# A change to a kernel

A Trainium2 kernel in raw Bass. Each change is traced through the code before it is run; then its result is given, and at the end why.

## The inputs

From the reference program:

~~~python
kernel_name = 'mk_gnn_preln_d2_gnn_r32_90ac50'
~~~

The reference program's inputs, by name, type and shape:

~~~text
x: float32 [3125, 128]
src: int32 [50000]
dst: int32 [50000]
L0_gnn_W1: float32 [256, 256]
L0_gnn_b1: float32 [256]
L0_gnn_W2: float32 [512, 128]
L0_gnn_b2: float32 [128]
L1_gnn_W_l0: float32 [256, 128]
L1_gnn_b_l0: float32 [256]
L1_gnn_W_r0: float32 [256, 128]
L1_gnn_W_l1: float32 [256, 256]
L1_gnn_b_l1: float32 [256]
L1_gnn_W_r1: float32 [256, 256]
L1_gnn_W_lin1: float32 [256, 256]
L1_gnn_b_lin1: float32 [256]
L1_gnn_W_lin2: float32 [128, 256]
L1_gnn_b_lin2: float32 [128]
~~~

## The kernel

This version passes the check below. Parts that the changes do not touch are left out, as marked.

~~~python
from contextlib import ExitStack
import concourse.bass as bass
from concourse import mybir
F32 = mybir.dt.float32
F16 = mybir.dt.float16
I32 = mybir.dt.int32
ALU = mybir.AluOpType
ACT = mybir.ActivationFunctionType
AX = mybir.AxisListType.X
ds = bass.ds
N = 3125
E = 50000
D = 128
H = 256
P = 125
S = N // P
ER = 125
EC = E // ER
WD = 5
NWIN = N // WD
KEY = 128
WKEY = WD * S * KEY
CAP = 128
GW = 4
QG = NWIN // P
DIV_M, DIV_S = 4195, 19
C = 500
NFULL = N // C
NCH = NFULL + 1
BANK = 512
NW = 14
HALVES = {True: ((0, 2), (2, 4)), False: ((0, 1),)}
LN_SCALE = 4096.0
# ... lines 34 to 39 stand in the diff
def width(full):
    return C if full else N - NFULL * C
def sage_program(nc, x, src, dst, W1, b1, W2, b2, Wl0, bl0, Wr0, Wl1, bl1, Wr1, Wa, ba, Wb, bb, out):
    ctx = ExitStack()
    with ctx:
        def sb(name, cols, dt=F32):
            return ctx.enter_context(nc.sbuf_tensor(name, [128, cols], dt))
        sems = {}
        def sem(name):
            if name not in sems:
                sems[name] = ctx.enter_context(nc.semaphore(name))
            return sems[name]
        def over(t, at, cols, dt):
            n = cols * (2 if dt == F16 else 4) // 2
            v = t[:, at // 2:at // 2 + n]
            return v if dt == F16 else v.bitcast(dt)
        key_d = nc.dram_tensor("key_d", [E + ER * 2], F32, kind="Internal").ap()
# ... lines 57 to 60 left out
        hs_d1 = nc.dram_tensor("hs_d1", [N, 2 * D], F16, kind="Internal").ap()
        hs_d2 = nc.dram_tensor("hs_d2", [N, 2 * D], F16, kind="Internal").ap()
        hs_d3 = nc.dram_tensor("hs_d3", [N, 2 * D], F16, kind="Internal").ap()
        hs_d4 = nc.dram_tensor("hs_d4", [N, 2 * H], F16, kind="Internal").ap()
        adj = sb("adj", S * N + 1, F16)
        hs_a = sb("hs_a", S * 2 * D, F16)
        hs_b = sb("hs_b", S * 2 * H, F16)
        wts = sb("wts", 1024)
        invc = sb("invc", C)
        aggT = sb("aggT", 2 * C)
        actT = sb("actT", 2 * C)
        zT = sb("zT", C)
        identf = sb("identf", 128)
        identh = sb("identh", 128, F16)
        st = sb("st", 24)
        iota = sb("iota", P * GW, F16)
        col = sb("col", 40)
        ps = ctx.enter_context(nc.psum_tensor("ps", [128, 8 * BANK], F32))
        def bank(i, cols=BANK, rows=128):
            return ps[0:rows, i * BANK:i * BANK + cols]
        b1c, b2c, bl0c, bl1c, bac, bbc = (col[:, 0:2], col[:, 2:3], col[:, 3:5], col[:, 5:7], col[:, 7:9], col[:, 9:10])
        s3, is3, b3s = col[:, 10:12], col[:, 12:14], col[:, 14:16]
# ... lines 83 to 89 stand in the diff
        bndz = col[:, 26:27]
        mhalf = col[:, 28:32]
        o = [0]
        def lay(cols, dt):
            at = o[0]
            o[0] += (cols * (2 if dt == F16 else 4) + 63) // 64 * 64
            return over(adj, at, cols, dt)
# ... lines 97 to 117 stand in the diff
        iota5 = lay(C, F16)[0:ER]
        zeros = lay(C, F16)[0:ER]
        onesh = lay(128, F16)[0:ER]
        oh = lay(C, F16)[0:ER]
# ... lines 122 to 127 stand in the diff
        by_window = lambda t: t.rearrange("p (v w) -> p v w", w=GW)
        ohp = [by_window(over(hs_b, up + 2560 + 1024 * i, P * GW, F16)) for i in range(4)]
        ohn = [by_window(over(hs_b, up + 6656 + 1024 * i, P * GW, F16)) for i in range(4)]
        iota4 = by_window(iota)
        selfT = over(hs_b, up + 10752, C, F32)
        xin, yc, sqb, x1b = (over(hs_b, up + 2048 * i, 4 * D, F32)[0:P] for i in range(4))
        selfc = over(hs_b, up + 8192, C, F32)
        bns = over(hs_b, up + 10240, 4 * 6, F32)[0:P]
        mv = over(hs_b, up + 10368, 4 * 2, F32)[0:P]
        w4 = over(hs_a, 0, 1792, F32)
        x1in = over(hs_a, 7168, 4 * D, F32)[0:P]
        outb = over(hs_a, 9216, 4 * D, F32)[0:P]
        w1v = wts[:, 0:512].rearrange("p (k o) -> p k o", k=2)
        w2v = wts[:, 512:1024].rearrange("p (k o) -> p k o", k=4)
        ha = hs_a[0:P]
# ... lines 143 to 150 stand in the diff
            return v[:, :, part, :]
        class Link:
            def __init__(self, eng, name, base=0):
                self.eng, self.sem, self.base, self.n = eng, sem(name), base, 0
            def __call__(self, ins):
                self.n += 1
                ins.then_inc(self.sem, 1)
                self.eng.wait_ge(self.sem, self.base + self.n)
        def wait_past(eng, name, value):
            if not isinstance(value, int) or value > 0:
                eng.wait_ge(sem(name), value)
        def chunks(eng, emit):
            emit(0, True)
# ... lines 164 to 195 stand in the diff
            lk(last)
            if in_loop:
                lk.eng.sem_inc(sem(p + "stats_seen"), 1)
            for t in range(T):
                last = nc.vector.bn_aggr(mean_var[:, 2 * t:2 * t + 2], stats[:, 6 * t:6 * t + 6])
            lk(last)
            mv2 = tiles(mean_var[:, 0:2 * T], 2)
            nc.vector.tensor_scalar(out_v, mv2[:, :, 1], 1e-5, LN_SCALE ** -2, ALU.add, ALU.mult).then_inc(sem(p + "var"), 1)
            nc.vector.tensor_tensor(tiles(XC[:, 0:T * D], D), tiles(X[:, 0:T * D], D),
                                    mv2[:, :, 0:1].to_broadcast([P, T, D]), ALU.subtract).then_inc(sem(p + "centred"), 1)
        block = ctx.enter_context(nc.Block())
        h0v = ha.rearrange("p (t k d) -> p t k d", k=2, d=D)
        WN = {"l0": (0, 1, 2), "r0": (256, 1, 2), "l1": (512, 2, 2), "r1": (1024, 2, 2), "a": (1536, 2, 2), "b": (2048, 2, 1)}
        def sp_layers(sp, slow):
            if not slow:
                sp.wait_ge(sem("inverse"), 1)
                with nc.allow_non_contiguous_dma(reason="runs of 5 inverse degrees"):
                    sp.dma_start(inv_d.rearrange("(g q j) -> q g j", q=P, j=WD),
                                 deg.rearrange("q (g j) -> q g j", j=WD)).then_inc(sem("inv_out"), 16)
            else:
                def store_inv(c, full):
                    sp.wait_ge(sem("sd_inv"), c + 1)
                    sp.dma_start(inv_d[ds(c * C, width(full))].rearrange("(o e) -> o e", o=1),
                                 invc[0:1, 0:width(full)]).then_inc(sem("inv_out"), 16)
                    sp.wait_ge(sem("inv_out"), 16 * c + 16)
                    sp.sem_inc(sem("inv_out_seen"), 1)
                chunks(sp, store_inv)
            ninv = NCH if slow else 1
            sp.wait_ge(sem("inv_out"), 16 * ninv)
# ... lines 225 to 237 left out
            sp.wait_ge(sem("n_low"), 1)
# ... lines 239 to 249 left out
            sp.dma_start(wts[:, 0:512], wt_d[:, 0:512]).then_inc(sem("w0_in"), 16)
# ... lines 251 to 255 left out
            def load_x(c, full):
                sp.dma_start(tiles(xin[:, 0:width(full) // P * D], D),
                             x[ds(c * C, width(full)), :].rearrange("(t p) d -> p t d", p=P)).then_inc(sem("p2_x"), 16)
# ... lines 259 to 261 left out
            def step2(c, full, nxt):
# ... lines 263 to 270 left out
                sp.dma_start(x1_d[ds(c * C, width(full)), :].rearrange("(t p) d -> p t d", p=P),
                             tiles(x1b[:, 0:width(full) // P * D], D)).then_inc(sem("p2_x1_out"), 16)
# ... lines 273 to 294 left out
            def step4(c, full, nxt):
# ... lines 296 to 299 left out
                sp.dma_start(out[ds(c * C, width(full)), :].rearrange("(t p) d -> p t d", p=P),
                             tiles(outb[:, 0:width(full) // P * D], D)).then_inc(sem("p4_out"), 16)
# ... lines 302 to 305 left out
        def branch(eng, layers):
            eng.wait_ge(sem("flag"), 1)
# ... lines 308 to 312 left out
        def pool_layers(pool, slow):
# ... lines 314 to 318 left out
            def gathers(ph, hd, w, c):
                with pool.Fori(0, EC) as j:
                    u = c * EC + j
                    pool.wait_ge(sem(f"p{ph}_edge"), 2 * u + 2)
                    pool.sem_inc(sem(f"p{ph}_edge_seen"), 1)
                    pool.indirect_dma_start(gbuf[:, 0:2 * w], None, hd,
                                            bass.IndirectOffsetOnAxis(idx, 0)).then_inc(sem(f"p{ph}_gathered"), 16)
# ... lines 326 to 336 left out
            def rstd2(c, full):
                nt = width(full) // P
                pool.wait_ge(sem("p2_var"), c + 1)
                nc.gpsimd.tensor_tensor(st[0:P, 16:16 + nt], st[0:P, 12:12 + nt], mhalf[0:P, 0:nt], ALU.pow).then_inc(sem("p2_rstd"), 1)
# ... lines 341 to 344 left out
        def dve_slow(dve, ph, c):
            with dve.Fori(0, EC) as j:
# ... lines 347 to 349 left out
                nc.vector.tensor_scalar(oh, iota5, dstrel[:, ds(j, 1)], None, ALU.is_equal).then_inc(sem(f"p{ph}_edge"), 1)
            dve.wait_ge(sem(f"p{ph}_edge"), 2 * EC * (c + 1))
            Link(dve, f"dve_slow{ph}", c)(nc.vector.tensor_scalar(dstrel, dstrel, float(-C), None, ALU.add))
        def pe_slow(pe, ph, c, full, accs, w):
# ... lines 354 to 356 left out
            with pe.Fori(0, EC) as j:
                u = c * EC + j
# ... lines 359 to 369 left out
        def dve_layers(dve, slow):
            if slow:
                dve.wait_ge(sem("slow_consts"), 3)
                dve.sem_inc(sem("p0_edge_used"), 1)
                Link(dve, "dve_s0")(nc.vector.tensor_copy(dstrel, dstf))
                def degrees(c, full):
                    n = width(full)
                    lk = Link(dve, "dve_s1", c)
                    dve_slow(dve, 0, c)
                    dve.wait_ge(sem("p0_agg"), c + 1)
                    wait_past(dve, "inv_out", 16 * c)
                    lk(nc.vector.tensor_scalar(invc[:, 0:n], bank(2, n), 1.0, None, ALU.max))
                    nc.vector.reciprocal(invc[:, 0:n], invc[:, 0:n]).then_inc(sem("sd_inv"), 1)
                chunks(dve, degrees)
            def slow_reset(ph):
                if slow:
                    dve.sem_inc(sem(f"p{ph}_edge_used"), 1)
                    Link(dve, f"dve_s{ph + 1}")(nc.vector.tensor_copy(dstrel, dstf))
            def group(g, slot, full, wait):
# ... lines 389 to 391 left out
                for oh, key in ((ohp[slot], kp), (ohn[slot], kn)):
                    last = nc.vector.tensor_tensor(oh[:, :, 0:nw], iota4[:, :, 0:nw],
                                                   key[:, ds(win, nw)].unsqueeze(1).to_broadcast([128, P, nw]), ALU.is_equal)
# ... lines 395 to 398 left out
                    group(c * S + i, i - 1, full, c * S + i - 3)
            def build_rest(c, full):
                group(c * S + 3, 2, full, c * S)
                with dve.Fori(0, (S - 4) // 3) as h:
# ... lines 403 to 408 stand in the diff
                dve.wait_ge(sem("p1_agg"), c + 1)
                wait_past(dve, "p1_h1", 2 * c)
                nc.vector.tensor_tensor(aggT[:, 0:n], bank(2, n), invc[:, 0:n], ALU.mult).then_inc(sem("p1_agg_out"), 1)
            def self_out(c, full):
# ... lines 413 to 415 left out
                nc.vector.tensor_scalar(selfT[:, 0:n], bank(7, n), b2c, None, ALU.add).then_inc(sem("p1_self"), 1)
            def low(c, full):
                nt = width(full) // P
                dve.wait_ge(sem("p1_high"), c + 1)
                nc.vector.tensor_tensor(hs_write(hbz, c, full, 1, D), tiles(bank(3, nt * D, P), D),
                                        hs_write(hbz, c, full, 0, D), ALU.subtract).then_inc(sem("p1_low"), 1)
            def slow1(c, full):
# ... lines 423 to 425 left out
                low(c, full)
            def step1(c, full, nxt, first=False, second=False):
                if nxt is not None:
                    build_first(c + 1, nxt)
                if not first:
                    agg_out(c - 1, True)
                    if not second:
                        low(c - 2, True)
# ... lines 434 to 436 left out
                    self_out(c - 1, True)
            slow_reset(1)
            if slow:
                chunks(dve, slow1)
# ... lines 441 to 446 stand in the diff
                    step1(c, True, True)
                step1(NFULL - 1, True, False)
                step1(NFULL, False, None)
                agg_out(NFULL, False)
                low(NFULL - 1, True)
                self_out(NFULL, False)
                low(NFULL, False)
            slow_reset(2)
            dve.wait_ge(sem("p1_self_out"), 16 * NCH)
            def step2(c, full):
                n = width(full)
                nt = n // P
                lk = Link(dve, "dve2", 3 * c)
                if slow:
                    dve_slow(dve, 2, c)
                o2 = aggT[:, 0:n]
# ... lines 463 to 465 left out
                nc.vector.scalar_tensor_tensor(o2, ps[:, ds(c * BANK, n)], izs, invc[:, 0:n], ALU.mult, ALU.mult).then_inc(sem("p2_agg_out"), 1)
                dve.wait_ge(sem("p2_agg_out"), c + 1)
                dve.wait_ge(sem("p2_self"), 16 * c + 16)
                nc.vector.tensor_tensor(o2, o2, selfc[:, 0:n], ALU.add).then_inc(sem("p2_sum"), 1)
                bc = lambda a: a.unsqueeze(2).to_broadcast([P, nt, D])
                v = lambda t: tiles(t[:, 0:nt * D], D)
                m, sm, ls = st[0:P, 0:nt], st[0:P, 4:4 + nt], st[0:P, 8:8 + nt]
                y = tiles(bank(7, nt * D, P), D)
                dve.wait_ge(sem("p2_turned"), c + 1)
                lk(nc.vector.tensor_reduce(m, y, AX, ALU.max))
                nc.vector.tensor_tensor(v(yc), y, bc(m), ALU.subtract).then_inc(sem("p2_shifted"), 1)
# ... lines 477 to 479 left out
                nc.vector.tensor_tensor(v(x1b), v(xin), v(yc), ALU.add).then_inc(sem("p2_x_used"), 1)
                dve.wait_ge(sem("p2_exp"), c + 1)
                nc.vector.tensor_reduce(sm, v(sqb), AX, ALU.add).then_inc(sem("p2_expsum"), 1)
                dve.wait_ge(sem("p2_lse"), c + 1)
                dve.wait_ge(sem("p2_x_used"), c + 1)
                nc.vector.tensor_tensor(v(x1b), v(x1b), bc(ls), ALU.subtract).then_inc(sem("p2_x1"), 1)
                dve.wait_ge(sem("p2_x1"), c + 1)
                dve.sem_inc(sem("p2_x1_seen"), 1)
                ln_stats(lk, x1b, yc, nt, bns, mv, st[0:P, 12:12 + nt], "p2_", in_loop=True)
                dve.wait_ge(sem("p2_high"), c + 1)
                nc.vector.tensor_tensor(hs_write(ha, c, full, 1, D), v(sqb), hs_write(ha, c, full, 0, D),
                                        ALU.subtract).then_inc(sem("p2_low"), 1)
# ... lines 492 to 494 left out
            def step3(c, full):
# ... lines 496 to 502 left out
                nc.vector.tensor_tensor(aggT[:, 0:n], bank(2, n), invc[:, 0:n], ALU.mult).then_inc(sem("p3_agg_out"), 1)
                for k, (t0, t1) in enumerate(HALVES[full]):
                    dve.wait_ge(sem("p3_high"), 2 * c + k + 1)
                    nc.vector.tensor_tensor(hs_write(hbz, c, full, 1, H)[:, t0:t1], tiles(bank(6 + k, (t1 - t0) * H, P), H),
                                            hs_write(hbz, c, full, 0, H)[:, t0:t1], ALU.subtract).then_inc(sem("p3_low"), 1)
            chunks(dve, step3)
            slow_reset(4)
            def step4(c, full):
# ... lines 511 to 516 left out
                for h in range(2):
                    dve.wait_ge(sem("p4_agg"), 2 * c + h + 1)
                    nc.vector.tensor_tensor(aggT[:, h * C:h * C + n], bank(h, n), invc[:, 0:n], ALU.mult).then_inc(sem("p4_agg_out"), 1)
# ... lines 520 to 522 left out
                nc.vector.tensor_tensor(outb[:, 0:nt * D], bank(3, nt * D, P), x1in[:, 0:nt * D], ALU.add).then_inc(sem("p4_sum"), 1)
            chunks(dve, step4)
        def act_layers(act, slow):
            def build(c, full, a, b):
                nd = C // S if full else WD
                def group(g, k):
                    act.wait_ge(sem("counted"), g + 1)
                    at = g * (C // S) if full else NFULL * C + (g - NFULL * S) * WD
                    v = adj[0:P, 0:S * N].rearrange("p (t n) -> p t n", n=N)
                    nc.scalar.activation(v[:, :, ds(at, nd)], bank(k, nd * S, P).rearrange("p (d t) -> p t d", t=S),
                                         ACT.Copy).then_inc(sem("evicted"), 1)
# ... lines 534 to 538 left out
            def h0_turned(c, full):
                n = width(full)
                act.wait_ge(sem("p1_own"), c + 1)
                wait_past(act, "p1_h1", 2 * c)
                nc.scalar.activation(aggT[:, C:C + n], bank(6, n), ACT.Copy).then_inc(sem("p1_h0T"), 1)
            def relu(c, full):
                n = width(full)
                wait_past(act, "p1_selfs", c)
                for m in range(2):
                    act.wait_ge(sem("p1_h1"), 2 * c + m + 1)
                    nc.scalar.activation(actT[:, m * C:m * C + n], bank(4 + m, n), ACT.Relu, bias=b1c[:, m:m + 1]).then_inc(sem("p1_relu"), 1)
            def z_out(c, full):
# ... lines 551 to 553 left out
                nc.scalar.activation(zT[:, 0:n], bank(6, n), ACT.Identity, scale=zs).then_inc(sem("p1_zT"), 1)
            def high(c, full):
                nt = width(full) // P
                act.wait_ge(sem("p1_turned"), c + 1)
                nc.scalar.activation(hs_write(hbz, c, full, 0, D), tiles(bank(3, nt * D, P), D), ACT.Copy).then_inc(sem("p1_high"), 1)
            def whole(c, full):
                for part in (h0_turned, relu, z_out, high):
                    part(c, full)
            def step1(c, full, nxt, first=False, second=False):
                if not first:
                    h0_turned(c - 1, True)
                    if not second:
                        high(c - 2, True)
                for part, a, b in ((relu, 0, CUT1), (z_out, CUT1, CUT2), (None, CUT2, S - 1)):
                    if nxt is not None:
                        build(c + 1, nxt, a, b)
                    if part and not first:
                        part(c - 1, True)
# ... lines 572 to 580 stand in the diff
                step1(1, True, True, second=True)
                with act.Fori(2, NFULL - 1) as c:
                    step1(c, True, True)
                step1(NFULL - 1, True, False)
                step1(NFULL, False, None)
                high(NFULL - 1, True)
                whole(NFULL, False)
            def step2(c, full):
# ... lines 589 to 596 left out
                for t in range(nt):
                    last = nc.scalar.activation(sqb[:, t * D:(t + 1) * D], yc[:, t * D:(t + 1) * D], ACT.Relu,
                                                scale=st[0:P, 16 + t:17 + t])
                last.then_inc(sem("p2_relu"), 1)
                act.wait_ge(sem("p2_relu"), c + 1)
                nc.scalar.activation(hs_write(ha, c, full, 0, D), tiles(v(sqb), D), ACT.Copy).then_inc(sem("p2_high"), 1)
            chunks(act, step2)
            act.wait_ge(sem("p2_x1_out"), 16 * NCH)
            def step3(c, full):
# ... lines 606 to 609 left out
                nc.scalar.activation(aggT[:, C:C + n], bank(3, n), ACT.Copy).then_inc(sem("p3_ownT"), 1)
                wait_past(act, "p3_turned", 2 * c)
                for m in range(2):
                    act.wait_ge(sem("p3_h3"), 2 * c + m + 1)
                    nc.scalar.activation(actT[:, m * C:m * C + n], bank(4 + m, n), ACT.Relu, bias=b3s[:, m:m + 1],
                                         scale=s3[:, m:m + 1]).then_inc(sem("p3_relu"), 1)
                for k, (t0, t1) in enumerate(HALVES[full]):
                    act.wait_ge(sem("p3_turned"), 2 * c + k + 1)
                    nc.scalar.activation(hs_write(hbz, c, full, 0, H)[:, t0:t1], tiles(bank(6 + k, (t1 - t0) * H, P), H),
                                         ACT.Copy).then_inc(sem("p3_high"), 1)
            chunks(act, step3)
            h3T = wts[:, 0:2 * C]
            def step4(c, full):
                n = width(full)
                for m in range(2):
# ... lines 625 to 627 left out
                    nc.scalar.activation(h3T[:, m * C:m * C + n], bank(2 + m, n), ACT.Copy).then_inc(sem("p4_ownT"), 1)
                for m in range(2):
                    act.wait_ge(sem("p4_h4"), 2 * c + m + 1)
                    nc.scalar.activation(actT[:, m * C:m * C + n], bank(4 + m, n), ACT.Relu, bias=bl1c[:, m:m + 1]).then_inc(sem("p4_relu"), 1)
                for m in range(2):
                    act.wait_ge(sem("p4_lin1"), 2 * c + m + 1)
                    nc.scalar.activation(aggT[:, m * C:m * C + n], bank(6 + m, n), ACT.Relu, bias=bac[:, m:m + 1]).then_inc(sem("p4_relu2"), 1)
                act.wait_ge(sem("p4_lin2"), c + 1)
                nc.scalar.activation(h3T[:, 0:n], bank(2, n), ACT.Identity, bias=bbc).then_inc(sem("p4_lin2T"), 1)
            chunks(act, step4)
        def pe_layers(pe, slow):
# ... lines 639 to 673 left out
                own(ha, D, 0, 6, c, full).then_inc(sem("p1_own"), 1)
            def hidden1(c, full):
                n = width(full)
                wait_past(pe, "p1_relu", 2 * c)
                pe.wait_ge(sem("p1_h0T"), c + 1)
                pe.wait_ge(sem("p1_agg_out"), c + 1)
                for m in range(2):
                    dense(4 + m, n, [(w1v[:, 0, m * 128:m * 128 + 128], aggT[:, C:C + n]),
                                     (w1v[:, 1, m * 128:m * 128 + 128], aggT[:, 0:n])]).then_inc(sem("p1_h1"), 1)
            def second1(c, full):
                n = width(full)
                pe.wait_ge(sem("p1_relu"), 2 * c + 2)
                dense(6, n, [(w2v[:, 2 + m, :], actT[:, m * C:m * C + n]) for m in range(2)]).then_inc(sem("p1_zm"), 1)
                wait_past(pe, "p1_self", c)
                dense(7, n, [(w2v[:, m, :], actT[:, m * C:m * C + n]) for m in range(2)]).then_inc(sem("p1_selfs"), 1)
# ... lines 689 to 728 left out
            pe.wait_ge(sem("n_low"), 1)
            pe.wait_ge(sem("w1_scaled"), 1)
# ... lines 731 to 796 left out
            def hidden3(c, full):
# ... lines 798 to 801 left out
                for m in range(2):
                    dense(4 + m, n, [(wts[:, 256 + m * 128:384 + m * 128], aggT[:, C:C + n]),
                                     (wts[:, m * 128:m * 128 + 128], aggT[:, 0:n])]).then_inc(sem("p3_h3"), 1)
            def turn3(c, full):
                pe.wait_ge(sem("p3_relu"), 2 * c + 2)
                wait_past(pe, "p3_low", 2 * c)
                for k, (t0, t1) in enumerate(HALVES[full]):
                    for t in range(t0, t1):
                        for m in range(2):
                            at = ((t - t0) * 2 + m) * 128
                            last = nc.tensor.transpose(bank(6 + k, 4 * D, P)[:, at:at + 128],
                                                       actT[:, m * C + t * P:m * C + (t + 1) * P], identf[:])
# ... lines 814 to 820 left out
            h3T = wts[:, 0:2 * C]
            def own4(c, full):
                wait_past(pe, "p4_lin2T", c)
                own(hbz, H, 0, 2, c, full).then_inc(sem("p4_own"), 1)
                wait_past(pe, "p4_sum", c)
                own(hbz, H, 1, 3, c, full).then_inc(sem("p4_own"), 1)
            def hidden4(c, full):
# ... lines 828 to 832 left out
                for m in range(2):
                    o = slice(m * 128, m * 128 + 128)
                    dense(4 + m, n, [(r1v[:, 0, o], h3T[:, 0:n]), (r1v[:, 1, o], h3T[:, C:C + n]),
                                     (l1v[:, 0, o], aggT[:, 0:n]), (l1v[:, 1, o], aggT[:, C:C + n])]).then_inc(sem("p4_h4"), 1)
            def lin1(c, full):
# ... lines 838 to 840 left out
                for m in range(2):
                    o = slice(m * 128, m * 128 + 128)
                    dense(6 + m, n, [(av[:, k, o], actT[:, k * C:k * C + n]) for k in range(2)]).then_inc(sem("p4_lin1"), 1)
            def lin2(c, full):
                n = width(full)
                pe.wait_ge(sem("p4_relu2"), 2 * c + 2)
                dense(2, n, [(bv[:, k, :], aggT[:, k * C:k * C + n]) for k in range(2)]).then_inc(sem("p4_lin2"), 1)
            def turn4(c, full):
                pe.wait_ge(sem("p4_lin2T"), c + 1)
                for t in range(width(full) // P):
                    last = nc.tensor.transpose(bank(3, 4 * D, P)[:, t * D:(t + 1) * D], h3T[:, t * P:(t + 1) * P], identf[:])
                last.then_inc(sem("p4_turned"), 1)
            staged(4, [(fixed(0), hbz, H, 0), (fixed(1), hbz, H, 1)],
# ... lines 854 to 856 left out
                for part in (own4, hidden4, lin1, lin2, turn4):
                    part(NFULL, False)
        @block.sync
# ... lines 860 to 881 stand in the diff
        @block.gpsimd
        def _(pool):
            nc.gpsimd.memset(identf[:], 0.0).then_inc(sem("pool"), 1)
            nc.gpsimd.memset(identh[:], 0.0).then_inc(sem("pool"), 1)
# ... lines 886 to 892 stand in the diff
                nc.gpsimd.affine_select(out=t[:], in_=t[:], compare_op=ALU.not_equal, fill=1.0, base=0,
                                        pattern=[[-1, 128]], channel_multiplier=1).then_inc(sem("ident"), 1)
            nc.gpsimd.iota(thr, [[WD * P, QG]], base=0, channel_multiplier=WD,
                           allow_small_or_imprecise_dtypes=True).then_inc(sem("iota"), 1)
            nc.gpsimd.iota(iota4, [[1, P], [0, GW]], base=0, channel_multiplier=0,
                           allow_small_or_imprecise_dtypes=True).then_inc(sem("iota"), 1)
            pool.wait_ge(sem("rowi"), 1)
            pool.wait_ge(sem("key_out"), 32)
# ... lines 901 to 912 stand in the diff
            lk = Link(dve, "dve")
            dve.wait_ge(sem("dst_in"), 16)
            nc.vector.tensor_copy(dstf, dst_i).then_inc(sem("dstf"), 1)
            dve.wait_ge(sem("src_in"), 16)
            lk(nc.vector.tensor_scalar(t_i, src_i, float(DIV_M), None, ALU.mult))
            lk(nc.vector.tensor_scalar(s_i, t_i, DIV_S, None, ALU.logical_shift_right))
            dve.wait_ge(sem("dstf"), 1)
            lk(nc.vector.scalar_tensor_tensor(keyf, dstf, float(S * KEY), src_i, ALU.mult, ALU.add))
            nc.vector.scalar_tensor_tensor(keyf, s_i, float(KEY - P), keyf, ALU.mult, ALU.add).then_inc(sem("keys"), 1)
            dve.wait_ge(sem("ident"), 2)
            nc.vector.tensor_scalar(diag, identf[0:ER, 0:ER], dstf[:, 0:1], None, ALU.mult).then_inc(sem("diag"), 1)
# ... lines 924 to 976 stand in the diff
                lk(nc.vector.tensor_scalar(bound, bound, TOP, None, ALU.mult))
# ... lines 978 to 1026 stand in the diff
                at, kt, mt = WN[name]
                for k in range(kt):
# ... lines 1029 to 1050 stand in the diff
def kernel(**inputs):
    import numpy as _np
    import concourse.bacc as _bacc
    from concourse import mybir as _mybir
# ... lines 1055 to 1065 left out
~~~

## The check

Each version is built for the chip and then run in the instruction-level simulator with its race detector on. The run must end, and the outputs must be finite and agree with the reference within bounds. A version can fail by a data race, a semaphore race, a deadlock, NaN or inf, wrong values, a read of memory that it has not written, or a refusal by the build. The simulator fills memory that was never written with NaN and refuses most reads of bytes that still belong to an earlier tile.

## Change 1, to the kernel above

~~~diff
--- before.py
+++ after.py
@@ -34,6 +34,7 @@
 LN_BOUND = 11.5
 TOP = 32768.0
 SLOT0 = 3
+XA = 10
 CUT1, CUT2 = 6, 12
 EXP_MASK = 0x7F800000
 EXP_FLIP = 254 << 23
@@ -83,7 +84,8 @@
         zs, izs = col[:, 16:17], col[:, 17:18]
         bnd = col[:, 18:20]
         tmp2 = col[:, 20:22]
-        epsc = col[:, 22:23]
+        bl0a = col[:, 32:34]
+        b1a = col[:, 34:36]
         ones_c = col[:, 23:24]
         flag_f = col[:, 24:25]
         flag_i = col[:, 25:26].bitcast(I32)
@@ -97,21 +99,21 @@
         dst_i, src_i, t_i, s_i = (lay(EC, I32)[0:ER] for _ in range(4))
         dstf, keyf, dstrel = (lay(EC, F32)[0:ER] for _ in range(3))
         rows = lay(QG * EC, F32)[0:P]
-        gk = lay(QG * CAP, F32)[0:P]
-        scr = lay(2 * H * QG, F32)
-        xs0, xc0, sq0 = (lay(S * D, F32)[0:P] for _ in range(3))
+        junk = [lay(128, F32)[0:P] for _ in range(3 * QG)]
+        absw = lay(768, F32)
         wn = lay(2304, F32)
         wt_s = lay(2304, F32)
         thr = lay(QG, F32)[0:P]
         wbase = lay(QG, F32)[0:P]
-        cnt = lay(8 * QG, F32)[0:P]
+        below = lay(QG, F32)[0:P]
         rowi = lay(QG, I32)[0:P]
         rowf = lay(QG, F32)[0:P]
         starti = lay(QG, I32)[0:P]
         diag = lay(ER, F32)[0:ER]
         onesf = lay(128, F32)
-        deg = lay(QG * WD, F32)[0:P]
-        st0 = lay(S * 4, F32)[0:P]
+        bns0 = lay(S * 6, F32)[0:P]
+        mv0 = lay(S * 2, F32)[0:P]
+        var0, nmean0, rstd0, nmr0, mhalf0 = (lay(S, F32)[0:P] for _ in range(5))
         k_i = lay(NWIN, I32)
         kp_i = lay(NWIN, I32)
         padk = lay(256, F32)
@@ -122,6 +124,13 @@
         gbuf = lay(2 * H, F16)[0:ER]
         idx = lay(1, I32)[0:ER]
         assert o[0] <= S * N * 2
+        gk = aggT[0:P, 0:QG * CAP]
+        cnt = aggT[0:P, QG * CAP:QG * CAP + QG * (WD + 1)].rearrange("p (g j) -> p g j", j=WD + 1)
+        deg = aggT[0:P, QG * (CAP + WD + 1):QG * (CAP + WD + 1) + QG * WD]
+        junk4 = [t.bitcast(F16)[0:P, i * CAP:(i + 1) * CAP] for t, n in ((actT[:, :], 2 * 2 * C // CAP), (zT[:, :], 2 * C // CAP))
+                 for i in range(n)]
+        assert len(junk4) >= QG * (WD - 1)
+        xs0 = over(hs_b, 0, S * D, F32)[0:P]
         up = S * 2 * D * 2
         kp = over(hs_b, up, NWIN, F16)
         kn = over(hs_b, up + 1280, NWIN, F16)
@@ -143,8 +152,6 @@
         hbz = hs_b[0:P]
         def tiles(t, w):
             return t.rearrange("p (t d) -> p t d", d=w)
-        def absolute(o, v):
-            return nc.vector.tensor_scalar(o.bitcast(I32), v.bitcast(I32), 0x7FFFFFFF, None, ALU.bitwise_and)
         def hs_write(h, c, full, part, w):
             n = width(full) // P
             v = h[:, ds(c * (4 * 2 * w), n * 2 * w)].rearrange("p (t k d) -> p t k d", k=2, d=w)
@@ -164,32 +171,6 @@
             with eng.Fori(1, NFULL) as c:
                 emit(c, True)
             emit(NFULL, False)
-        def ln_dve(dve, lk, p, k, X, XC, SQ, stat, T, hi, lo, before=None):
-            m, v = stat[:, 0:T], stat[:, T:2 * T]
-            bc = lambda a: a.unsqueeze(2).to_broadcast([P, T, D])
-            X3, XC3, SQ3 = (tiles(t, D) for t in (X, XC, SQ))
-            lk(nc.vector.tensor_reduce(m, X3, AX, ALU.add))
-            lk(nc.vector.tensor_scalar(m, m, 1.0 / D, None, ALU.mult))
-            nc.vector.tensor_tensor(XC3, X3, bc(m), ALU.subtract).then_inc(sem(p + "centred"), 1)
-            if before:
-                before()
-            dve.wait_ge(sem(p + "squares"), k)
-            nc.vector.tensor_reduce(v, SQ3, AX, ALU.add).then_inc(sem(p + "sumsq"), 1)
-            dve.wait_ge(sem(p + "std"), k)
-            lk(nc.vector.reciprocal(v, v))
-            lk(nc.vector.tensor_scalar(v, v, LN_SCALE, None, ALU.mult))
-            dve.wait_ge(sem(p + "centred"), k)
-            nc.vector.tensor_tensor(SQ3, XC3, bc(v), ALU.mult).then_inc(sem(p + "normed"), 1)
-            dve.wait_ge(sem(p + "high"), k)
-            nc.vector.scalar_tensor_tensor(lo, SQ3, 0.0, hi, ALU.max, ALU.subtract).then_inc(sem(p + "low"), 1)
-        def ln_act(act, p, k, XC, SQ, stat, T, hi):
-            v = stat[:, T:2 * T]
-            act.wait_ge(sem(p + "centred"), k)
-            nc.scalar.activation(SQ, XC, ACT.Square).then_inc(sem(p + "squares"), 1)
-            act.wait_ge(sem(p + "sumsq"), k)
-            nc.scalar.activation(v, v, ACT.Sqrt, bias=epsc[0:P], scale=1.0 / D).then_inc(sem(p + "std"), 1)
-            act.wait_ge(sem(p + "normed"), k)
-            nc.scalar.activation(hi, tiles(SQ, D), ACT.Relu).then_inc(sem(p + "high"), 1)
         def ln_stats(lk, X, XC, T, stats, mean_var, out_v, p, in_loop=False):
             for t in range(T):
                 last = nc.vector.bn_stats(stats[:, 6 * t:6 * t + 6], X[:, t * D:(t + 1) * D])
@@ -403,6 +384,17 @@
                     for k in range(3):
                         g = c * S + 3 * h + 4 + k
                         group(g, k, full, g - 2)
+            def degrees_of_windows():
+                lk = Link(dve, "dve_deg")
+                for j in range(1, WD):
+                    for g in range(QG):
+                        last = nc.vector.tensor_scalar(junk4[(j - 1) * QG + g], gk[:, g * CAP:(g + 1) * CAP], float(j * S * KEY), None,
+                                                       ALU.is_lt, ALU.add, accum_out=cnt[:, g, j:j + 1])
+                lk(last)
+                lk(nc.vector.tensor_tensor(deg.rearrange("p (g j) -> p g j", j=WD), cnt[:, :, 1:WD + 1], cnt[:, :, 0:WD],
+                                           ALU.subtract))
+                lk(nc.vector.tensor_scalar(deg, deg, 1.0, None, ALU.max))
+                nc.vector.reciprocal(deg, deg).then_inc(sem("inverse"), 1)
             def agg_out(c, full):
                 n = width(full)
                 dve.wait_ge(sem("p1_inv"), 16 * c + 16)
@@ -441,6 +433,7 @@
             else:
                 build_first(0, True)
                 build_rest(0, True)
+                degrees_of_windows()
                 step1(0, True, True, first=True)
                 step1(1, True, True, second=True)
                 with dve.Fori(2, NFULL - 1) as c:
@@ -572,9 +565,7 @@
             if slow:
                 chunks(act, whole)
             else:
-                act.wait_ge(sem("n_low"), 1)
                 act.wait_ge(sem("wt_out"), 16)
-                act.wait_ge(sem("inv_out"), 16)
                 act.wait_ge(sem("onehot"), 1)
                 build(0, True, 0, S - 1)
                 step1(0, True, True, first=True)
@@ -860,22 +851,24 @@
         def _(sp):
             sp.dma_start(dst_i, dst.rearrange("(r e) -> r e", r=ER)).then_inc(sem("dst_in"), 16)
             sp.dma_start(src_i, src.rearrange("(r e) -> r e", r=ER)).then_inc(sem("src_in"), 16)
-            sp.dma_start(tiles(xs0, D), x.rearrange("(t p) d -> p t d", p=P)).then_inc(sem("x_in"), 16)
-            n = 0
+            sp.wait_ge(sem("padk"), 1)
+            sp.dma_start(key_d[E:E + 250].rearrange("(o e) -> o e", o=1), padk[0:1, 0:250]).then_inc(sem("key_out"), 16)
+            def load_x(t0, t1, name):
+                sp.dma_start(tiles(xs0[:, t0 * D:t1 * D], D),
+                             x[t0 * P:t1 * P, :].rearrange("(t p) d -> p t d", p=P)).then_inc(sem(name), 16)
+            load_x(0, XA, "x_in_a")
+            sp.wait_ge(sem("keys"), 1)
+            sp.dma_start(key_d[0:E].rearrange("(r e) -> r e", r=ER), keyf).then_inc(sem("key_out"), 16)
+            load_x(XA, S, "x_in_b")
             for name, w in (("l0", Wl0), ("r0", Wr0), ("l1", Wl1), ("r1", Wr1), ("a", Wa), ("b", Wb)):
                 at, kt, mt = WN[name]
                 sp.dma_start(wn[:, at:at + kt * mt * 128].rearrange("p (m k) -> p m k", m=mt),
                              w.rearrange("(m p) k -> p m k", p=128)).then_inc(sem("w_in"), 16)
-                n += 1
             sp.dma_start(w1v, W1.rearrange("(k p) o -> p k o", p=128)).then_inc(sem("w_in"), 16)
             sp.dma_start(w2v, W2.rearrange("(k p) o -> p k o", p=128)).then_inc(sem("w_in"), 16)
             for dstc, b, k in ((b1c, b1, 2), (bl0c, bl0, 2), (bl1c, bl1, 2), (bac, ba, 2), (b2c, b2, 1), (bbc, bb, 1)):
                 with nc.allow_non_contiguous_dma(reason="one bias per partition"):
                     sp.dma_start(dstc, b.rearrange("(k p) -> p k", k=k)).then_inc(sem("w_in"), 16)
-            sp.wait_ge(sem("keys"), 1)
-            sp.dma_start(key_d[0:E].rearrange("(r e) -> r e", r=ER), keyf).then_inc(sem("key_out"), 16)
-            sp.wait_ge(sem("padk"), 1)
-            sp.dma_start(key_d[E:E + 250].rearrange("(o e) -> o e", o=1), padk[0:1, 0:250]).then_inc(sem("key_out"), 16)
             sp.wait_ge(sem("wt"), 5)
             sp.dma_start(wt_d, wt_s).then_inc(sem("wt_out"), 16)
             branch(sp, sp_layers)
@@ -886,7 +879,7 @@
             nc.gpsimd.memset(padk[:, :], 1.2e7).then_inc(sem("padk"), 1)
             nc.gpsimd.memset(onesf[:, :], 1.0).then_inc(sem("ones"), 1)
             nc.gpsimd.memset(ones_c, 1.0).then_inc(sem("ones"), 1)
-            nc.gpsimd.memset(epsc, 1e-5).then_inc(sem("ones"), 1)
+            nc.gpsimd.memset(mhalf0, -0.5).then_inc(sem("mhalf0"), 1)
             nc.gpsimd.memset(mhalf, -0.5).then_inc(sem("mhalf"), 1)
             pool.wait_ge(sem("pool"), 2)
             for t in (identf, identh):
@@ -901,12 +894,21 @@
             for g in range(QG):
                 pool.indirect_dma_start(rows[:, g * EC:(g + 1) * EC], None,
                                         key_d[0:E].rearrange("(r e) -> r e", e=EC),
-                                        bass.IndirectOffsetOnAxis(rowi[:, g:g + 1], 0)).then_inc(sem(f"rows{g}"), 16)
+                                        bass.IndirectOffsetOnAxis(rowi[:, g:g + 1], 0)).then_inc(sem(f"gathered{g}"), 16)
             pool.wait_ge(sem("starti"), 1)
             for g in range(QG):
                 pool.indirect_dma_start(gk[:, g * CAP:(g + 1) * CAP], None,
                                         key_d.rearrange("(e o) -> e o", o=1),
-                                        bass.IndirectOffsetOnAxis(starti[:, g:g + 1], 0)).then_inc(sem(f"gk{g}"), 16)
+                                        bass.IndirectOffsetOnAxis(starti[:, g:g + 1], 0)).then_inc(sem(f"gathered{g}"), 16)
+            pool.wait_ge(sem("mhalf0"), 1)
+            pool.wait_ge(sem("n_var"), 2)
+            nc.gpsimd.tensor_tensor(rstd0, var0, mhalf0, ALU.pow).then_inc(sem("n_rstd"), 1)
+            pool.wait_ge(sem("n_rstd"), 1)
+            nc.gpsimd.tensor_tensor(nmr0, nmean0, rstd0, ALU.mult).then_inc(sem("n_rstd"), 1)
+            pool.wait_ge(sem("n_relu"), 1)
+            nc.gpsimd.tensor_copy(h0v[:, :, 0, :], tiles(xs0, D)).then_inc(sem("n_high"), 1)
+            pool.wait_ge(sem("n_high"), 1)
+            nc.gpsimd.tensor_tensor(h0v[:, :, 1, :], tiles(xs0, D), h0v[:, :, 0, :], ALU.subtract).then_inc(sem("n_low"), 1)
             branch(pool, pool_layers)
         @block.vector
         def _(dve):
@@ -924,53 +926,31 @@
             dve.wait_ge(sem("iota"), 2)
             dve.wait_ge(sem("firsts"), 1)
             for g in range(QG):
-                last = nc.vector.tensor_scalar(scr[0:P, 0:ER], bank(0, ER, P), thr[:, g:g + 1], None, ALU.is_lt, ALU.add,
+                last = nc.vector.tensor_scalar(junk[g][:, 0:ER], bank(0, ER, P), thr[:, g:g + 1], None, ALU.is_lt, ALU.add,
                                                accum_out=rowf[:, g:g + 1])
-                lk(last)
+            lk(last)
             lk(nc.vector.tensor_scalar(rowf, rowf, -1.0, 0.0, ALU.add, ALU.max))
             nc.vector.tensor_copy(rowi, rowf).then_inc(sem("rowi"), 1)
-            lk(nc.vector.tensor_scalar(wbase, thr, float(S * KEY), None, ALU.mult))
-            dve.wait_ge(sem("x_in"), 16)
-            def starts():
-                for g in range(QG):
-                    dve.wait_ge(sem(f"rows{g}"), 16)
-                    lk(nc.vector.tensor_scalar(scr[0:P, 0:EC], rows[:, g * EC:(g + 1) * EC], wbase[:, g:g + 1], None,
-                                               ALU.is_lt, ALU.add, accum_out=cnt[:, g:g + 1]))
-                lk(nc.vector.scalar_tensor_tensor(rowf, rowf, float(EC), cnt[:, 0:QG], ALU.mult, ALU.add))
-                nc.vector.tensor_copy(starti, rowf).then_inc(sem("starti"), 1)
-            ln_dve(dve, lk, "n_", 1, xs0, xc0, sq0, st0, S, h0v[:, :, 0, :], h0v[:, :, 1, :], before=starts)
+            nc.vector.tensor_scalar(wbase, thr, float(S * KEY), None, ALU.mult).then_inc(sem("wbase"), 1)
+            for t in range(S):
+                if t in (0, XA):
+                    dve.wait_ge(sem("x_in_b" if t else "x_in_a"), 16)
+                last = nc.vector.bn_stats(bns0[:, 6 * t:6 * t + 6], xs0[:, t * D:(t + 1) * D])
+            last.then_inc(sem("n_stats"), 1)
+            dve.wait_ge(sem("wbase"), 1)
             for g in range(QG):
-                dve.wait_ge(sem(f"gk{g}"), 16)
-                v = gk[:, g * CAP:(g + 1) * CAP]
-                nc.vector.tensor_scalar(v, v, wbase[:, g:g + 1], None, ALU.subtract).then_inc(sem("relative"), 1)
-            dve.wait_ge(sem("relative"), QG)
-            c3 = cnt[:, 0:(WD + 1) * QG].rearrange("p (g j) -> p g j", j=WD + 1)
-            for g in range(QG):
-                for j in range(WD + 1):
-                    last = nc.vector.tensor_scalar(scr[0:P, 0:CAP], gk[:, g * CAP:(g + 1) * CAP], float(j * S * KEY), None,
-                                                   ALU.is_lt, ALU.add, accum_out=c3[:, g, j:j + 1])
-                    lk(last)
-            d3 = deg.rearrange("p (g j) -> p g j", j=WD)
-            lk(nc.vector.tensor_tensor(d3, c3[:, :, 1:WD + 1], c3[:, :, 0:WD], ALU.subtract))
-            nc.vector.tensor_reduce(flag_f[0:P], deg, AX, ALU.add).then_inc(sem("held"), 1)
-            lk(nc.vector.tensor_scalar(deg, deg, 1.0, None, ALU.max))
-            nc.vector.reciprocal(deg, deg).then_inc(sem("inverse"), 1)
-            dve.wait_ge(sem("held_sum"), 1)
-            nc.vector.tensor_scalar(flag_i[0:1], bank(1, 1, 1), float(E), None, ALU.is_equal).then_inc(sem("flag"), 1)
-            dve.wait_ge(sem("keysT"), 1)
-            lk(nc.vector.tensor_copy(k_i[:, 0:4 * P], bank(2, 4 * P)))
-            lk(nc.vector.tensor_copy(k_i[:, 4 * P:NWIN], bank(3, P)))
-            lk(nc.vector.tensor_scalar(kp_i, k_i, KEY - 1, None, ALU.bitwise_and))
-            lk(nc.vector.tensor_copy(kp[:, :], kp_i))
-            lk(nc.vector.tensor_scalar(k_i, k_i, 7, None, ALU.arith_shift_right))
-            lk(nc.vector.tensor_scalar(kn[:, :], k_i, 200.0, -1.0, ALU.min, ALU.max))
-            dve.wait_ge(sem("w_in"), 16 * NW)
-            wa = scr[:, 0:512]
-            lk(nc.vector.tensor_reduce(bnd, wn[:, 0:256].rearrange("p (m k) -> p m k", m=2), AX, ALU.add, apply_absolute_value=True))
-            lk(nc.vector.tensor_reduce(tmp2, wn[:, 256:512].rearrange("p (m k) -> p m k", m=2), AX, ALU.add, apply_absolute_value=True))
+                dve.wait_ge(sem(f"gathered{g}"), 16)
+                last = nc.vector.tensor_scalar(rows[:, g * EC:(g + 1) * EC], rows[:, g * EC:(g + 1) * EC], wbase[:, g:g + 1], None,
+                                               ALU.is_lt, ALU.add, accum_out=below[:, g:g + 1])
+            lk(last)
+            lk(nc.vector.scalar_tensor_tensor(rowf, rowf, float(EC), below, ALU.mult, ALU.add))
+            nc.vector.tensor_copy(starti, rowf).then_inc(sem("starti"), 1)
+            dve.wait_ge(sem("absw"), 1)
+            nc.vector.tensor_reduce(bnd, wn[:, 0:256].rearrange("p (m k) -> p m k", m=2), AX, ALU.add, apply_absolute_value=True)
+            lk(nc.vector.tensor_reduce(tmp2, wn[:, 256:512].rearrange("p (m k) -> p m k", m=2), AX, ALU.add,
+                                       apply_absolute_value=True))
             lk(nc.vector.tensor_tensor(bnd, bnd, tmp2, ALU.add))
-            lk(absolute(tmp2, bl0c))
-            lk(nc.vector.scalar_tensor_tensor(bnd, bnd, LN_BOUND, tmp2, ALU.mult, ALU.add))
+            lk(nc.vector.scalar_tensor_tensor(bnd, bnd, LN_BOUND, bl0a, ALU.mult, ALU.add))
             def pow2(scale, inverse, bound):
                 lk(nc.vector.tensor_scalar(bound, bound, 1e-20, None, ALU.max))
                 lk(nc.vector.reciprocal(bound, bound))
@@ -978,49 +958,76 @@
                 lk(nc.vector.tensor_scalar(scale.bitcast(I32), bound.bitcast(I32), EXP_MASK, None, ALU.bitwise_and))
                 lk(nc.vector.tensor_scalar(inverse.bitcast(I32), scale.bitcast(I32), -1.0, float(EXP_FLIP), ALU.mult, ALU.add))
             pow2(s3, is3, bnd)
-            lk(nc.vector.tensor_tensor(b3s, bl0c, s3, ALU.mult))
-            dve.sem_inc(sem("scale3"), 1)
-            lk(absolute(wa, wts[:, 0:512]))
-            absolute(scr[:, 512:768], wts[:, 768:1024]).then_inc(sem("absw"), 1)
-            lk(absolute(tmp2, b1c))
+            nc.vector.tensor_tensor(b3s, bl0c, s3, ALU.mult).then_inc(sem("scale3"), 1)
             dve.wait_ge(sem("bound1"), 1)
-            nc.vector.scalar_tensor_tensor(bnd, bank(0, 2), LN_BOUND, tmp2, ALU.mult, ALU.add).then_inc(sem("bound1s"), 1)
+            nc.vector.scalar_tensor_tensor(bnd, bank(0, 2), LN_BOUND, b1a, ALU.mult, ALU.add).then_inc(sem("bound1s"), 1)
+            dve.wait_ge(sem("n_stats"), 1)
+            for t in range(S):
+                last = nc.vector.bn_aggr(mv0[:, 2 * t:2 * t + 2], bns0[:, 6 * t:6 * t + 6])
+            lk(last)
+            mv2 = tiles(mv0, 2)
+            nc.vector.tensor_scalar(var0, mv2[:, :, 1], 1e-5, LN_SCALE ** -2, ALU.add, ALU.mult).then_inc(sem("n_var"), 1)
+            nc.vector.tensor_scalar(nmean0, mv2[:, :, 0], -1.0, None, ALU.mult).then_inc(sem("n_var"), 1)
             dve.wait_ge(sem("boundz"), 1)
             lk(nc.vector.tensor_copy(bndz, bank(0, 3)[:, 2:3]))
             pow2(zs, izs, bndz)
-            nc.vector.tensor_scalar(wts[:, 0:512], wts[:, 0:512], 1.0 / LN_SCALE, None, ALU.mult).then_inc(sem("w1_scaled"), 1)
+            for g in range(QG):
+                dve.wait_ge(sem(f"gathered{g}"), 32)
+                v = gk[:, g * CAP:(g + 1) * CAP]
+                nc.vector.tensor_scalar(v, v, wbase[:, g:g + 1], None, ALU.subtract).then_inc(sem("relative"), 1)
+            for g in range(QG):
+                dve.wait_ge(sem("relative"), g + 1)
+                for j in (0, WD):
+                    last = nc.vector.tensor_scalar(junk[(1 + j // WD) * QG + g], gk[:, g * CAP:(g + 1) * CAP],
+                                                   float(j * S * KEY), None, ALU.is_lt, ALU.add, accum_out=cnt[:, g, j:j + 1])
+            lk(last)
+            lk(nc.vector.tensor_tensor(below, cnt[:, :, WD], cnt[:, :, 0], ALU.subtract))
+            nc.vector.tensor_reduce(flag_f[0:P], below, AX, ALU.add).then_inc(sem("held"), 1)
+            dve.wait_ge(sem("keysT"), 1)
+            nc.vector.tensor_copy(k_i[:, 0:4 * P], bank(2, 4 * P))
+            lk(nc.vector.tensor_copy(k_i[:, 4 * P:NWIN], bank(3, P)))
+            dve.wait_ge(sem("held_sum"), 1)
+            nc.vector.tensor_scalar(flag_i[0:1], bank(1, 1, 1), float(E), None, ALU.is_equal).then_inc(sem("flag"), 1)
+            lk(nc.vector.tensor_scalar(kp_i, k_i, KEY - 1, None, ALU.bitwise_and))
+            nc.vector.tensor_copy(kp[:, :], kp_i).then_inc(sem("split"), 1)
+            lk(nc.vector.tensor_scalar(k_i, k_i, 7, None, ALU.arith_shift_right))
+            nc.vector.tensor_scalar(kn[:, :], k_i, 200.0, -1.0, ALU.min, ALU.max).then_inc(sem("split"), 1)
+            dve.wait_ge(sem("split"), 2)
             branch(dve, dve_layers)
         @block.scalar
         def _(act):
-            act.wait_ge(sem("ones"), 3)
-            ln_act(act, "n_", 1, xc0, sq0, st0, S, h0v[:, :, 0, :])
-            act.wait_ge(sem("scale3"), 1)
+            act.wait_ge(sem("w_in"), 16 * NW)
+            nc.scalar.activation(absw[:, 0:512], wts[:, 0:512], ACT.Abs)
+            nc.scalar.activation(absw[:, 512:768], wts[:, 768:1024], ACT.Abs)
+            nc.scalar.activation(b1a, b1c, ACT.Abs)
+            nc.scalar.activation(bl0a, bl0c, ACT.Abs).then_inc(sem("absw"), 1)
+            nc.scalar.activation(wts[:, 0:512], wts[:, 0:512], ACT.Copy, scale=1.0 / LN_SCALE).then_inc(sem("w1_scaled"), 1)
             for k in range(5):
                 act.wait_ge(sem("wturned"), k + 1)
+                turned = ps[:, (4 + k % 4) * BANK:(5 + k % 4) * BANK]
                 if k == 0:
-                    nc.scalar.activation(wt_s[:, 0:512], bank(4), ACT.Copy, scale=1.0 / LN_SCALE).then_inc(sem("wt"), 1)
+                    nc.scalar.activation(wt_s[:, 0:512], turned, ACT.Copy, scale=1.0 / LN_SCALE).then_inc(sem("wt"), 1)
+                    act.wait_ge(sem("scale3"), 1)
                 elif k < 3:
                     for kt in range(2):
                         last = nc.scalar.activation(wt_s[:, 512 * k + 256 * kt:512 * k + 256 * kt + 256],
-                                                    bank(4 + k % 2)[:, 256 * kt:256 * kt + 256], ACT.Identity, scale=is3[:, kt:kt + 1])
+                                                    turned[:, 256 * kt:256 * kt + 256], ACT.Identity, scale=is3[:, kt:kt + 1])
                     last.then_inc(sem("wt"), 1)
                 else:
                     n = 512 if k == 3 else 256
-                    nc.scalar.activation(wt_s[:, 512 * k:512 * k + n], bank(4 + k % 2, n), ACT.Copy).then_inc(sem("wt"), 1)
+                    nc.scalar.activation(wt_s[:, 512 * k:512 * k + n], turned[:, 0:n], ACT.Copy).then_inc(sem("wt"), 1)
+            act.wait_ge(sem("n_rstd"), 2)
+            for t in range(S):
+                v = xs0[:, t * D:(t + 1) * D]
+                last = nc.scalar.activation(v, v, ACT.Relu, bias=nmr0[:, t:t + 1], scale=rstd0[:, t:t + 1])
+            last.then_inc(sem("n_relu"), 1)
             branch(act, act_layers)
         @block.tensor
         def _(pe):
-            pe.wait_ge(sem("ones"), 3)
+            pe.wait_ge(sem("ones"), 2)
             pe.wait_ge(sem("ident"), 2)
             pe.wait_ge(sem("diag"), 1)
             nc.tensor.matmul(bank(0, ER, P), onesf[0:ER, 0:P], diag, start=True, stop=True).then_inc(sem("firsts"), 1)
-            pe.wait_ge(sem("relative"), QG)
-            for g in range(QG):
-                at = 2 * BANK + g * P if g < 4 else 3 * BANK
-                last = nc.tensor.transpose(ps[:, at:at + P], gk[:, g * CAP:(g + 1) * CAP], identf[0:P, 0:P])
-            last.then_inc(sem("keysT"), 1)
-            pe.wait_ge(sem("held"), 1)
-            nc.tensor.matmul(bank(1, 1, 1), flag_f[0:P], onesf[0:P, 0:1], start=True, stop=True).then_inc(sem("held_sum"), 1)
             pe.wait_ge(sem("w_in"), 16 * NW)
             blocks = []
             for name in ("l0", "r0", "l1", "r1", "a", "b"):
@@ -1029,22 +1036,30 @@
                     for m in range(mt):
                         blocks.append(wn[:, at + (m * kt + k) * 128:at + (m * kt + k) * 128 + 128])
             for n, b in enumerate(blocks):
-                if n % 4 == 0 and n >= 8:
-                    pe.wait_ge(sem("wt"), n // 4 - 1)
-                last = nc.tensor.transpose(bank(4 + (n // 4) % 2)[:, (n % 4) * 128:(n % 4) * 128 + 128], b, identf[:])
+                if n == 16:
+                    pe.wait_ge(sem("wt"), 1)
+                last = nc.tensor.transpose(bank(4 + (n // 4) % 4)[:, (n % 4) * 128:(n % 4) * 128 + 128], b, identf[:])
                 if n % 4 == 3 or n == len(blocks) - 1:
                     last.then_inc(sem("wturned"), 1)
             pe.wait_ge(sem("absw"), 1)
+            pe.wait_ge(sem("rowi"), 1)
             for m in range(2):
                 for k in range(2):
-                    last = nc.tensor.matmul(bank(0)[:, m:m + 1], scr[:, k * 256 + m * 128:k * 256 + m * 128 + 128], ones_c,
+                    last = nc.tensor.matmul(bank(0)[:, m:m + 1], absw[:, k * 256 + m * 128:k * 256 + m * 128 + 128], ones_c,
                                             start=(k == 0), stop=(k == 1))
             last.then_inc(sem("bound1"), 1)
             pe.wait_ge(sem("bound1s"), 1)
             for m in range(2):
-                last = nc.tensor.matmul(bank(0)[:, 2:3], scr[:, 512 + m * 128:640 + m * 128], bnd[:, m:m + 1],
+                last = nc.tensor.matmul(bank(0)[:, 2:3], absw[:, 512 + m * 128:640 + m * 128], bnd[:, m:m + 1],
                                         start=(m == 0), stop=(m == 1))
             last.then_inc(sem("boundz"), 1)
+            for g in range(QG):
+                pe.wait_ge(sem("relative"), g + 1)
+                at = 2 * BANK + g * P if g < 4 else 3 * BANK
+                last = nc.tensor.transpose(ps[:, at:at + P], gk[:, g * CAP:(g + 1) * CAP], identf[0:P, 0:P])
+            last.then_inc(sem("keysT"), 1)
+            pe.wait_ge(sem("held"), 1)
+            nc.tensor.matmul(bank(1, 1, 1), flag_f[0:P], onesf[0:P, 0:1], start=True, stop=True).then_inc(sem("held_sum"), 1)
             branch(pe, pe_layers)
 _INS = ["x", "src", "dst", "L0_gnn_W1", "L0_gnn_b1", "L0_gnn_W2", "L0_gnn_b2", "L1_gnn_W_l0", "L1_gnn_b_l0", "L1_gnn_W_r0",
         "L1_gnn_W_l1", "L1_gnn_b_l1", "L1_gnn_W_r1", "L1_gnn_W_lin1", "L1_gnn_b_lin1", "L1_gnn_W_lin2", "L1_gnn_b_lin2"]
~~~

### Trace

1. Inventory, in diff order.
- Constant XA=10.
- col: epsc (22) leaves; bl0a (32:34) and b1a (34:36) arrive.
- Scratch in adj: scr, xs0, xc0, sq0, st0, gk, cnt and deg leave; junk, absw, below, bns0, mv0, var0, nmean0, rstd0, nmr0 and mhalf0 arrive.
- gk, cnt and deg move to aggT, junk4 to actT/zT, xs0 to hs_b.
- absolute, ln_dve and ln_act are removed.
- degrees_of_windows is added between DVE's build_rest(0) and step1(0).
- ACT drops its waits on n_low and inv_out.
- SP: pad keys first, x in two loads, keys before weights.
- Pool: gathered{g} replaces rows/gk semaphores; the norm's pow, mult, high and low parts are added.
- DVE prologue is reordered; ACT takes Abs, weight scaling and the norm's Relu; PE uses banks 4 to 7 and turns keys last.

2. Do the new overlays fit? gk is 5*128 = 640 columns, cnt is 640:670, deg is 670:695, inside aggT's 1000. junk4 needs 20 slices: actT gives 2000//128 = 15 and zT 1000//128 = 7. xs0 is 25*128*4 = 12800 bytes and `up` is 25*2*128*2 = 12800, so kp starts exactly after it. junk's highest index is (1+1)*5+4 = 14 of 15. The col slices avoid bndz at 26 and mhalf at 28:32.

3. Are the key gathers ordered? SP sends pad keys after padk and keyf after keys; Pool waits `key_out` 32, the full total of both. DVE waits gathered{g} 16 for rows. The second DMA on that semaphore is issued after starti, which follows all five of those waits, so the shared semaphore never has two DMAs in flight. The wait for 32 covers gk.

4. The row search: five accumulating ops write different junk and rowf columns, and `lk(last)` waits for the last on strict FIFO DVE. rowi is copied, then rowf is later rewritten after the gathers. wbase has its own semaphore and wait. `below` is written by accum_out, waited on through lk, and read next.

5. Norm: DVE waits x_in_a at t=0 and x_in_b at t=10. bn_stats signals n_stats and bn_aggr follows that wait. n_var reaches 2; Pool waits mhalf0 and n_var 2, computes 4096/std, waits n_rstd 1, and computes the bias. ACT waits n_rstd 2, then Relu with [P,1] scale and bias in place. Pool waits n_relu, writes the high half, waits n_high, writes the low half. All operands are SBUF, legal for Pool; no read precedes a writer. The scale equals the former LN_SCALE factor.

6. Weights: ACT waits w_in 16*14, and there are 6+2+6 = 14 loads. Abs reads wts before the in-place Copy in ACT's order. DVE and PE wait absw. bl0a and b1a are completed by the absw increment on bl0a. PE waits w1_scaled in its layers.

7. PSUM: 18 blocks give five groups in banks 4,5,6,7,4. At n=16 PE waits wt 1, so bank 4 has been read. ACT's groups read the matching `4 + k % 4`. Bank 0 is rewritten after rowi, which follows DVE's reads of firsts. bound1s closes the read of columns 0:2 before boundz. Does a layer matmul reach banks 4 to 7 before ACT reads them? The printed writers, hidden1 and second1, follow p1_h0T or p1_relu from ACT, later in ACT's order; own in bank 6 and the count banks have left-out lines, which are not guessed at.

8. Can the prologue deadlock? DVE: rowi, n_stats, starti, then absw, scale3. ACT: absw, wt 1, scale3, the rest, then n_rstd. PE: firsts, transposes (needs wt 1, before ACT's scale3 wait), bound1, boundz. DVE gives bound1s and n_var, Pool answers, and DVE goes on to relative. PE turns the keys and held gives held_sum. Flag fires. SP needs padk, keys and wt 5 only. No cycle. In the layers SP waits inverse, which DVE reaches after the chunk 0 groups; ACT no longer waits on inv_out, so it can evict chunk 0 meanwhile. No cycle there.

9. adj is overwritten by ACT's build(0), starting after wt_out and counted. The Pool, PE and DVE readers of adj scratch finish before flag or before n_rstd 2, and counted follows DVE's one-hot groups. The wt_s DMA is closed by wt_out. Former deg in adj was guarded by ACT's inv_out wait; now deg lies elsewhere, so its new neighbour must be examined.

10. Who overwrites aggT[:, 670:695]? ACT's h0_turned: `aggT[:, C:C + n]`, columns 500:1000 for chunk 0. Who reads it last? SP's `sp.dma_start(inv_d..., deg...)` after inverse, signalling inv_out. Is the write held until inv_out reaches 16?

11. Follow ACT. build(0), then step1(0, first=True) calls build(1, ...) and skips h0_turned. These wait for counted of chunk 1, fed by DVE groups issued after degrees_of_windows. So the DVE accesses to gk, cnt and deg precede h0_turned(0). Then step1(1) begins with h0_turned(0): `act.wait_ge(sem("p1_own"), c + 1)`, and `wait_past(p1_h1, 0)` emits nothing.

12. Does p1_own 1 imply inv_out? The DMA's completion is known to SP, then to DVE by agg_out(0), which waits `p1_inv` 16. DVE calls agg_out(0) in its step1(1), after build_first(2), and only later builds the rest of chunk 2. ACT needs p1_own before evicting any of chunk 2, so PE's own(0) cannot depend on a full count of chunk 2. hidden1(0) waits both p1_h0T and p1_agg_out, but it comes after h0_turned(0). No printed wait carries inv_out back to ACT before that write. PE's own lines around 639 to 673 and its schedule are partly left out; own(0) would need an inverse-related wait there.

13. In time the gap is large: a DMA costs about 2 µs by the Trainium skill's DMA page, while chunk 1 must be counted before the write. Yet that page makes the completion semaphore the only evidence that the DMA is finished, so inverse alone orders only its start.

14. Remaining: junk4 in actT and zT is rewritten by relu(0) and z_out(0), after p1_h1 and so after agg_out(0). xs0 is last read by n_low, and high(0) writes hs_b after PE work that waits n_low. aggT[0:500] is rewritten by agg_out(0) behind p1_inv. cnt's j=0 and j=5 columns are written before held. These close.

15. Weighing: arithmetic, shapes, legality and progress hold. The open access is ACT's chunk 0 write over deg while SP's store of deg may still be reading, since the removed `act.wait_ge(sem("inv_out"), 16)` was the only ACT wait on that DMA printed. The forecast is a data race there, with real doubt because PE's left-out lines could order it, and because the two accesses are far apart in time.

Verdict before the run: it fails with a data race (chance of passing: 46 in 100).

### Result

The version failed with a data race.

~~~text
RaceCondition: Single-core race (core 0)
WRITE(aggT) without proper synchronization with prior op READ(aggT) that updates inv_out to 16, but this WRITE only waited on inv_out >= 0. The prior op is SDMA packets on HWDGE queue of SP (qSPDynamicHW) engines 0,1,2,3,4 (#21 on engine 0).
Prior Instruction I-89 :  SP DMACopy wait:S[inverse]>=1 out=[dt.float32@inv_d_set:[[5, 125], [625, 5], [1, 5]]] in=[dt.float32@aggT_set+670:[[1000, 125], [5, 5], [1, 5]]] queue=qSPDynamicHW mode=Copy oob_is_err=True cce_op=AluOpType.bypass single_packet=False ant_dge_precooked=True  update:S[inv_out]+=16
Current Instruction I-2786 : ACT Activation wait:S[p1_own]>=1 out=[dt.float32@aggT_set+500:[[1000, 128], [1, 500]]] in=[dt.float32@ps_set+3072:[[4096, 128], [1, 500]], 0, 1, 0] func=ActivationFunctionType.Copy  update:S[p1_h0T]++1
~~~

## Trying a fix

Steps 10 to 12 found this. I-89 is SP's store of `deg`, aggT columns 670:695; I-2786 is `h0_turned(0)` writing 500:1000. ACT observed inv_out >= 0, whereas completion needs 16. Restore its wait before `step1(1)`, preserving chunk 0 and 1 eviction overlap.

~~~diff
--- before.py
+++ after.py
@@ -570,4 +570,5 @@
                 build(0, True, 0, S - 1)
                 step1(0, True, True, first=True)
+                act.wait_ge(sem("inv_out"), 16)
                 step1(1, True, True, second=True)
                 with act.Fori(2, NFULL - 1) as c:
~~~

The wait orders the full DMA read before ACT's first aggT write. DVE raises `inverse` before its own step1(0), and SP's store needs nothing later from ACT, so the wait adds no cycle. The fast branch makes one increment of 16, so the count is exact. The slow branch never reads `deg` and is unchanged. The remaining doubt is a later overlay race hidden by this one, in lines left out; the printed orders for actT, zT and hs_b close. Chance of passing: 86 in 100.

The patched version passed the check.

The run confirms that the one wait clears the race and brings neither a deadlock nor another fault; the patched version was not run on a chip. It cures the fault: the store completes before ACT's first write to `aggT`. Only the order between the store and ACT's work from `step1(1, ...)` on is given back; chunks 0 and 1 are still evicted without waiting for `inv_out`. No other printed place needs the same mend.

## Why change 1 failed

The rule comes from the Trainium skill's DMA page: only the full completion increment shows that a DMA is done, so a wait on `inverse`, which starts the store, orders nothing after its reads. Before the change `deg` lay in the adj scratch, and ACT waited for `inv_out` before `build`. A chip has no other guard, so the store could pick up overwritten degrees. The whole of chunk 1's build lies between, so actual damage is unlikely; not run.

The trace in hindsight. The forecast was right. Steps 10 to 12 decided it: the overlap at 670 to 694, the first write in `step1(1)`, and no path from `inv_out` to ACT.

Step 9 is false in "readers of adj scratch finish before flag or before n_rstd 2": DVE reads `k_i` and `kp_i` in operations issued after the one that signals `flag`. What covers them is `dve.wait_ge(sem("split"), 2)` ahead of `counted`.

Steps 7, 12 and 14 leaned on left-out lines of PE and SP. The message settles the doubt in step 12: nothing in PE's hidden lines carries `inv_out` to ACT before that write. The time gap in step 13 did not save it. The patched version passed, so the other orders left open brought no fault in the check.

To carry over. When a buffer that a DMA still reads is moved onto one with other writers, or a wait on that DMA is removed, trace from the DMA's completion semaphore to the first write by each engine; a wait on the semaphore that started the DMA is not enough.
